# A change to a kernel

A Trainium2 kernel in raw Bass. Each change is traced through the code before it is run; then its result is given, and at the end why.

## The inputs

The reference program's inputs, by name, type and shape:

~~~text
x: float32 [8, 128, 256]
ctx_512: float32 [8, 128, 64]
L0_attn_Wq: float32 [256, 256]
L0_attn_bq: float32 [256]
L0_attn_Wk: float32 [256, 256]
L0_attn_bk: float32 [256]
L0_attn_Wv: float32 [256, 256]
L0_attn_bv: float32 [256]
L0_attn_Wo: float32 [256, 256]
L0_attn_bo: float32 [256]
L0_ffn_gate_w: float32 [8, 256]
L0_ffn_W: float32 [256, 256]
L0_ffn_atoms: float32 [64, 2048]
L0_ffn_expert_atom_weights: float32 [8, 64]
L0_ffn_importance: float32 [8, 2048]
L0_ffn_mask_idx: int32 [2048]
L1_attn_Wq: float32 [256, 256]
L1_attn_Wk: float32 [64, 256]
L1_attn_Wv: float32 [64, 256]
L1_attn_Wo: float32 [256, 256]
L1_xattn_Wq: float32 [256, 256]
L1_xattn_Wkv_expand: float32 [512, 64]
L1_xattn_Wout: float32 [256, 256]
L1_ffn_gate_w: float32 [256, 32]
L1_ffn_w_gate: float32 [32, 256, 176]
L1_ffn_w_up: float32 [32, 256, 176]
L1_ffn_w_down: float32 [32, 176, 256]
L1_ffn_sw_gate: float32 [256, 352]
L1_ffn_sw_up: float32 [256, 352]
L1_ffn_sw_down: float32 [352, 256]
~~~

## The kernel

This version passes the check below. Parts that the changes do not touch are left out, as marked.

~~~python
from contextlib import ExitStack
import numpy as np
# ... lines 3 to 8 stand in the diff
ALU = mybir.AluOpType
ACT = mybir.ActivationFunctionType
AX = mybir.AxisListType
B, S, D = 8, 128, 256
KT = D // 128
# ... lines 14 to 21 stand in the diff
GROUPS, TOP_GROUPS = 4, 2
UNITS = E1 + 2
MH = MI // 2
class Cfg:
    def __init__(self, name, wide, causal, scale, own_kv, project, rope, bias, out):
        self.name, self.causal, self.scale = name, causal, scale
        self.wide = wide
        self.own_kv, self.project, self.rope, self.bias, self.out = own_kv, project, rope, bias, out
        self.quads = 4 if wide else 8
        self.blocks = 16 if wide else 8
        self.kv_heads = 16 if wide else 8
        self.d = 16 if wide else 8
        self.kcols = 4 if wide else 1
# ... lines 35 to 38 left out
def wait_apart(T, eng, sem, value):
    eng.wait_ge(sem, value)
    eng.sem_inc(T.passed, 1)
class Stage:
    def __init__(self, nc, prefix):
        self.nc, self.prefix, self.sems = nc, prefix, []
    def sem(self, name):
        self.sems.append(self.nc.alloc_semaphore(f"{self.prefix}_{name}"))
        return self.sems[-1]
# ... lines 48 to 51 left out
            self.nc.clear_and_free_semaphores(self.sems)
            self.nc.all_engine_barrier()
def attention(nc, cfg, T):
    NQ, d, KVH = cfg.quads, cfg.d, cfg.kv_heads
# ... lines 56 to 62 stand in the diff
        proj_done = sem("proj_done")
# ... lines 64 to 73 stand in the diff
        exp_done = sem("exp_done")
        pv_done = sem("pv_done")
        rec_done = sem("rec_done")
        att_ready = sem("att_ready")
# ... lines 78 to 85 left out
        rstd_done = sem("rstd_done")
        ln_done = sem("ln_done")
        permuted = sem("permuted")
        rope_a = sem("rope_a")
# ... lines 90 to 105 stand in the diff
                if not cfg.own_kv:
# ... lines 107 to 116 stand in the diff
            if isinstance(n, int):
                eng.wait_ge(loaded[par], (n // 2 + 1) * per_load)
            else:
                eng.wait_ge(loaded[par], (n + (2 - par)) * (per_load // 2))
        @block.tensor
        def _(pe):
            def project(n):
                pe.wait_ge(xt_copied, n + 1)
                if not (isinstance(n, int) and n == 0):
                    pe.wait_ge(q_ready, n)
                    pe.wait_ge(k_ready, n)
                if cfg is ATTN0:
                    parts = [(PA[:, 0:512], T.a0_wqk), (PB[:, 0:256], T.a0_wv)]
                elif cfg is ATTN1:
                    parts = [(PA[:, 0:320], T.a1_wqkv[:, :, 0:320]), (PB[:, 0:64], T.a1_wqkv[:, :, 320:384])]
                else:
                    parts = [(PB[:, 0:256], T.x1_wq)]
                    pe.matmul(PA[:, 0:512], T.xT[0:CTX, 256:384], T.x1_wkv[0:CTX, :], start=True, stop=True)
                for out, w in parts:
# ... lines 136 to 162 stand in the diff
                    bank = SB[i % 2]
                    if cfg.causal:
# ... lines 165 to 172 stand in the diff
                if not (isinstance(b, int) and b == 0 and i < 2):
                    pe.wait_ge(exp_done, b * NQ + (i - 1))
                bank = STB[i % 2]
                if cfg.wide:
# ... lines 177 to 187 stand in the diff
                if i == 0:
                    pe.wait_ge(v_copied, b + 1)
                    if not (isinstance(b, int) and b == 0):
                        pe.wait_ge(att_ready, b)
                for j in range(4):
                    h = 4 * i + j
                    kv = h if cfg.wide else i
                    last = pe.matmul(PV[:, h * (d + 1):(h + 1) * (d + 1)], T.pt[i % 2][:, j * 128:(j + 1) * 128],
                                     T.vaug[par][:, kv * (d + 1):(kv + 1) * (d + 1)], start=True, stop=True)
                if i == NQ - 1:
                    last.then_inc(pv_done, 1)
            def project_out(m):
                pe.wait_ge(at_copied, m + 1)
                for j in range(KT):
                    last = pe.matmul(M[:, 0:256], T.atT[:, j * 128:(j + 1) * 128], T.wo[cfg.name][:, j, :],
                                     start=(j == 0), stop=(j == KT - 1))
                last.then_inc(out_done, 1)
# ... lines 205 to 212 stand in the diff
                        last = pe.transpose(M[0:CTX, 256:384], T.cs[1 - par][:], T.ident[:])
                    last.then_inc(xt_done, 1)
                scores(b, par)
                if cfg.out and has_prev:
                    pe.wait_ge(att_ready, b)
                    if has_next:
                        pe.wait_ge(xt_copied, b + 2)
                    else:
                        pe.wait_ge(nm_ready, b)
                    for j in range(KT):
                        last = pe.transpose(M[:, j * 128:(j + 1) * 128], T.att[:, j * 128:(j + 1) * 128], T.ident[:])
                    last.then_inc(at_done, 1)
# ... lines 225 to 231 stand in the diff
                    pe.wait_ge(xt_copied, b + 2)
# ... lines 233 to 246 stand in the diff
                for j in range(KT):
                    last = pe.transpose(M[:, j * 128:(j + 1) * 128], T.xs[0][:, j * 128:(j + 1) * 128], T.ident[:])
                if not cfg.own_kv:
# ... lines 250 to 256 stand in the diff
            with pe.Fori(0, B // 2 - 1) as i:
                iteration(i * 2 + 1, 1, True, True)
                iteration(i * 2 + 2, 0, True, True)
            iteration(B - 1, 1, True, False)
            if cfg.out:
                pe.wait_ge(att_ready, B)
                pe.wait_ge(nm_ready, B)
                for j in range(KT):
                    last = pe.transpose(M[:, j * 128:(j + 1) * 128], T.att[:, j * 128:(j + 1) * 128], T.ident[:])
# ... lines 266 to 268 left out
        def _(act):
            def copy_xt(n):
                act.wait_ge(xt_done, n + 1)
                last = act.activation(T.xT[:, 0:256], M[:, 0:256], ACT.Copy)
                if not cfg.own_kv:
                    last = act.activation(T.xT[0:CTX, 256:384], M[0:CTX, 256:384], ACT.Copy)
                last.then_inc(xt_copied, 1)
            def copy_proj(n, par):
# ... lines 277 to 279 left out
                vout = T.vaug[par][:, 0:KVH * (d + 1)].rearrange("p (h e) -> p h e", e=d + 1)[:, :, 0:d]
                if cfg is ATTN1:
                    act.activation(vout, PB[:, 0:64].rearrange("p (h e) -> p h e", e=d), ACT.Copy).then_inc(v_copied, 1)
                else:
# ... lines 284 to 295 stand in the diff
                if cfg.out and has_prev:
                    act.wait_ge(at_done, b)
                    act.activation(T.atT[:], M[:, 0:256], ACT.Copy).then_inc(at_copied, 1)
# ... lines 299 to 314 stand in the diff
                iteration(i * 2 + 1, 1, True, True)
                iteration(i * 2 + 2, 0, True, True)
            iteration(B - 1, 1, True, False)
            if cfg.out:
                act.wait_ge(at_done, B)
                act.activation(T.atT[:], M[:, 0:256], ACT.Copy).then_inc(at_copied, 1)
        @block.vector
        def _(dve):
            def proj(n, par):
                if cfg is ATTN0:
                    dve.wait_ge(proj_done, n + 1)
                    dve.tensor_tensor(T.qk[:, :], PA[:, 0:512], T.b_qk[:], ALU.add).then_inc(qk_copied, 1)
                    vout = T.vaug[par][:, :].rearrange("p (h e) -> p h e", e=d + 1)[:, :, 0:d]
                    dve.tensor_tensor(vout, PB[:, 0:256].rearrange("p (h e) -> p h e", e=d),
                                      T.b_v[:].rearrange("p (h e) -> p h e", e=d), ALU.add).then_inc(v_copied, 1)
                elif cfg is ATTN1:
                    dve.wait_ge(proj_done, n + 1)
                    src = PA[:, 0:320].rearrange("p (h e) -> p h e", e=d)
                    cos = T.rope[:, 0:8].unsqueeze(1).broadcast_to([128, 40, 8])
# ... lines 334 to 336 left out
                    dve.tensor_tensor(a, src, cos, ALU.mult).then_inc(rope_a, 1)
                    for lo in (0, half):
                        sin = T.rope[:, 8 + lo:8 + lo + half].unsqueeze(1).broadcast_to([128, 40, half])
                        dve.tensor_tensor(r[:, :, lo:lo + half], src[:, :, half - lo:d - lo], sin, ALU.mult).then_inc(rope_a, 1)
                    dve.wait_ge(rope_a, (n + 1) * 3)
                    dve.tensor_tensor(T.qk[:, 0:320], T.rope_a[:, :], T.rope_b[:, :], ALU.add).then_inc(qk_copied, 1)
# ... lines 343 to 358 stand in the diff
                dve.reciprocal(T.rec[:, 0:HEADS], pv[:, :, d]).then_inc(rec_done, 1)
                dve.wait_ge(rec_done, m + 1)
                dve.tensor_tensor(T.att[:, :].rearrange("p (h e) -> p h e", e=d), pv[:, :, 0:d],
                                  T.rec[:, 0:HEADS].unsqueeze(2).broadcast_to([128, HEADS, d]), ALU.mult).then_inc(att_ready, 1)
            def residual(m):
                x = T.x_all[:, bass.ds(m, 1), :].rearrange("p a c -> p (a c)")
                if cfg.out:
# ... lines 366 to 370 left out
                    dve.tensor_tensor(T.res[:], M[:, 0:256], x, ALU.add).then_inc(res_done, 1)
# ... lines 372 to 374 left out
            def norm(m):
# ... lines 376 to 381 left out
                dve.wait_ge(rstd_done, m + 1)
                x = T.x_all[:, bass.ds(m, 1), :].rearrange("p a c -> p (a c)")
                dve.tensor_scalar(x, T.res[:], T.mv[:, 0:1], T.rstd[:], ALU.subtract, ALU.mult).then_inc(ln_done, 1)
            def iteration(b, par, has_prev, has_next):
                if has_prev:
                    normalise(b - 1)
# ... lines 388 to 396 stand in the diff
                    proj(b + 1, 1 - par)
                if has_prev:
# ... lines 399 to 404 stand in the diff
            iteration(0, 0, False, True)
            with dve.Fori(0, B // 2 - 1) as i:
                iteration(i * 2 + 1, 1, True, True)
                iteration(i * 2 + 2, 0, True, True)
            iteration(B - 1, 1, True, False)
            normalise(B - 1)
            residual(B - 1)
# ... lines 412 to 437 stand in the diff
    def __call__(self, name, shape, dt=F32):
        size = int(np.prod(shape[1:])) * (2 if dt == BF16 else 4)
        size = (size + 31) // 32 * 32
        assert self.at + size <= self.end, f"{name} does not fit: {self.at + size} > {self.end}"
        t = self.nc.alloc_sbuf_tensor_at(name, list(shape), dt, offset=self.at)
        self.at += size
# ... lines 444 to 447 left out
    return x_all[:, bass.ds(t, 1), :].rearrange("p a c -> p (a c)")
def ktiles(w):
    return w.rearrange("(k p) n -> p k n", p=128)
def broadcast(v):
# ... lines 452 to 458 stand in the diff
             (T.b_v[:], broadcast(a["L0_attn_bv"])), (T.b_o[:], broadcast(a["L0_attn_bo"])),
             (T.a1_wqkv[:, :, 0:256], ktiles(a["L1_attn_Wq"])), (T.a1_wqkv[:, :, 256:320], ktiles(a["L1_attn_Wk"])),
             (T.a1_wqkv[:, :, 320:384], ktiles(a["L1_attn_Wv"])), (T.a1_wo[:], ktiles(a["L1_attn_Wo"])),
             (T.x1_wq[:], ktiles(a["L1_xattn_Wq"])), (T.x1_wkv[:], a["L1_xattn_Wkv_expand"]),
# ... lines 463 to 465 left out
    with ExitStack() as ctx:
        loaded = ctx.enter_context(nc.semaphore("first_loaded"))
        block = ctx.enter_context(nc.Block())
        @block.sync
        def _(sp):
            for dst, src in loads:
                sp.dma_start(dst, src).then_inc(loaded, 16)
        @block.gpsimd
        def _(pool):
            pool.memset(T.wd[64:128, UNITS - LOW:, :, :].rearrange("p u j n -> p (u j n)"), 0.0).then_inc(T.low_cleared, 1)
        @block.scalar
        def _(act):
            act.wait_ge(T.low_cleared, 1)
# ... lines 479 to 485 stand in the diff
            for i, m in enumerate((T.mask_qk, T.mask_kq)):
                dve.tensor_copy(m[:].rearrange("p (h k) -> p h k", h=4),
                                T.masks[:, i * 128:(i + 1) * 128].unsqueeze(1).broadcast_to([128, 4, 128]))
def ones_beside_v(nc, T, width):
    with ExitStack() as ctx:
        block = ctx.enter_context(nc.Block())
        heads = 16 if width == 17 else 8
        @block.vector
        def _(dve):
            for par in range(2):
                dve.memset(T.vaug[par][:, 0:heads * width].rearrange("p (h e) -> p h e", e=width)[:, :, width - 1], 1.0)
def sparse_experts(nc, a, T, F, banks):
    ST = NS // 128
    with Stage(nc, "m") as stage, ExitStack() as ctx:
        sem = stage.sem
# ... lines 501 to 510 left out
        block = ctx.enter_context(nc.Block())
# ... lines 512 to 514 left out
        def _(sp):
            for dst, src in ((F.eaw[:], a["L0_ffn_expert_atom_weights"]), (F.atoms[:], a["L0_ffn_atoms"]),
                             (F.imp[:], a["importance"]), (F.idx_row[:], broadcast(a["L0_ffn_mask_idx"])),
                             (F.idx_col[:], a["mask_idx_columns"])):
                sp.dma_start(dst, src).then_inc(loaded, 16)
            sp.wait_ge(cleared, 1)
            for j in range(KT):
                sp.dma_start(table[j * 128 * 256:(j + 1) * 128 * 256, :].rearrange("(p r) e -> p (r e)", p=128),
                             F.m_re[:, j, :]).then_inc(zeroed, 16)
            sp.wait_ge(placed, 16 * ST)
            for j in range(KT):
                sp.dma_start(F.m_re[:, j, :], table[j * 128 * 256:(j + 1) * 128 * 256, :]
                             .rearrange("(p r) e -> p (r e)", p=128)).then_inc(back, 16)
        @block.scalar
        def _(eng):
            eng.wait_ge(v, 1)
            eng.activation(F.eaw[:], F.eaw[:], ACT.Exp, bias=F.eawmax[:], accum_out=F.eawsum[:]).then_inc(act, 1)
            eng.activation(F.imp[:], F.imp[:], ACT.Exp, scale=-1.0).then_inc(act, 1)
        @block.tensor
        def _(pe):
            pe.wait_ge(v, 3)
            pe.transpose(bank_t[0:ATOMS, 0:E0], F.eaw[:], T.ident[0:E0, 0:E0]).then_inc(pe_s, 1)
# ... lines 537 to 549 left out
        def _(dve):
# ... lines 551 to 556 left out
            dve.tensor_scalar(F.eaw[:], F.eaw[:], F.eawsum[:], None, ALU.mult).then_inc(v, 1)
# ... lines 558 to 565 left out
            dve.tensor_tensor(F.imp[:], bank_d[:, 0:ST * E0], F.imp[:], ALU.mult).then_inc(v, 1)
            imp = F.imp[:].rearrange("p (t e) -> p t e", e=E0)
            steps = 7
            for part in range(3):
# ... lines 570 to 572 left out
                if part < 2:
                    dve.wait_ge(v, steps)
                    dve.tensor_tensor(imp, imp, F.w3[:, :, part * 8:(part + 1) * 8], ALU.subtract).then_inc(v, 1)
# ... lines 576 to 596 left out
        def _(pool):
# ... lines 598 to 604 left out
def ffn0(nc, T, F, banks):
    STEPS = 12
    with Stage(nc, "f0") as stage, ExitStack() as ctx:
        sem = stage.sem
        loaded = [sem("loaded0"), sem("loaded1")]
        xt_done = sem("xt_done")
# ... lines 611 to 619 left out
        rstd_done = sem("rstd_done")
        block = ctx.enter_context(nc.Block())
        pairs, base, tr = banks[0:4], banks[4], banks[5]
        @block.sync
        def _(sp):
            def load(t, par):
                sp.dma_start(F.xs[par][:], flat(T.x_all, t)).then_inc(loaded[par], 16)
            load(0, 0)
            load(1, 1)
            with sp.Fori(0, B // 2 - 1) as i:
                for par in range(2):
                    sp.wait_ge(xt_done, i * 2 + (par + 1))
                    load(i * 2 + (par + 2), par)
        @block.tensor
        def _(pe):
            def tile(i, par, first):
# ... lines 636 to 639 left out
                for j in range(KT):
                    last = pe.transpose(tr[:, j * 128:(j + 1) * 128], F.xs[par][:, j * 128:(j + 1) * 128], T.ident[:])
                last.then_inc(xt_done, 1)
# ... lines 643 to 658 left out
            with pe.Fori(1, B // 2) as i:
# ... lines 660 to 662 left out
        def _(act):
            with act.Fori(0, B // 2) as i:
                for par in range(2):
                    t = i * 2 + par
                    act.wait_ge(xt_done, t + 1)
                    act.activation(F.xT[par][:], tr[:, 0:256], ACT.Copy).then_inc(xt_copied, 1)
# ... lines 669 to 671 left out
        def _(pool):
            with pool.Fori(0, B) as t:
                pool.wait_ge(var_done, t + 1)
                pool.tensor_tensor(T.rstd[:], T.vare[:], T.half[:], ALU.pow).then_inc(rstd_done, 1)
        @block.vector
        def _(dve):
            with dve.Fori(0, B) as t:
# ... lines 679 to 686 left out
                dve.tensor_tensor(F.wdiff[:], F.top[:, 1:2], F.top[:, 0:1], ALU.subtract).then_inc(step, 1)
# ... lines 688 to 695 left out
                dve.tensor_tensor(F.p1[:], F.p0[:], F.wexp[:], ALU.mult).then_inc(step, 1)
                dve.tensor_scalar(F.rw[:], T.iota[:, 0:E0], F.topf[:, 0:1], F.p0[:], ALU.is_equal, ALU.mult).then_inc(step, 1)
                after(9)
                dve.tensor_scalar(F.rw1[:], T.iota[:, 0:E0], F.topf[:, 1:2], F.p1[:], ALU.is_equal, ALU.mult).then_inc(step, 1)
# ... lines 700 to 704 left out
                for e in range(E0):
# ... lines 706 to 709 left out
                    dve.scalar_tensor_tensor(F.acc[:, (e + 1) % 2, :], pairs[e // 2][:, (e % 2) * 256:(e % 2 + 1) * 256],
                                                   F.rw[:, e:e + 1], F.acc[:, e % 2, :], ALU.mult, ALU.add).then_inc(added, 1)
# ... lines 712 to 718 left out
                dve.wait_ge(rstd_done, t + 1)
                dve.tensor_scalar(x, acc, T.mv[:, 0:1], T.rstd[:], ALU.subtract, ALU.mult).then_inc(step, 1)
def route(nc, a, T, G, banks):
    with Stage(nc, "r") as stage, ExitStack() as ctx:
        sem = stage.sem
        xt_done = sem("xt_done")
# ... lines 725 to 728 left out
        block = ctx.enter_context(nc.Block())
        tr, logits = banks[0:2], banks[2]
        @block.gpsimd
        def _(pool):
            pool.memset(T.wd[64:128, 0:UNITS - LOW, :, :].rearrange("p u j n -> p (u j n)"), 0.0).then_inc(T.high_cleared, 1)
        @block.sync
        def _(sp):
            sp.wait_ge(T.high_cleared, 1)
            T.high_count = load_units(a, T, range(LOW, UNITS), sp, T.high_loaded)
        @block.tensor
        def _(pe):
            for t in range(B):
                if t >= 2:
                    pe.wait_ge(xt_copied, t - 1)
                for j in range(KT):
                    last = pe.transpose(tr[t % 2][:, j * 128:(j + 1) * 128], T.x_all[:, t, j * 128:(j + 1) * 128], T.ident[:])
                last.then_inc(xt_done, 1)
# ... lines 746 to 752 left out
        def _(act):
            for t in range(B):
                act.wait_ge(xt_done, t + 1)
                act.activation(G.xT[:, t, :], tr[t % 2][:, 0:256], ACT.Copy).then_inc(xt_copied, 1)
            act.wait_ge(logits_done, 1)
            act.activation(G.score[:], logits[:, 0:B * E1], ACT.Exp, scale=-1.0).then_inc(exp_done, 1)
        @block.vector
        def _(dve):
# ... lines 761 to 771 left out
            this = G.gmax[:].unsqueeze(3).broadcast_to([128, B, GROUPS, GROUPS])
            other = G.gmax[:].unsqueeze(2).broadcast_to([128, B, GROUPS, GROUPS])
            then(dve.tensor_tensor(G.before[:], other, this, ALU.is_gt))
            then(dve.tensor_tensor(G.tied[:], other, this, ALU.is_equal))
            lower = T.lower[:].rearrange("p (g h) -> p g h", g=GROUPS).unsqueeze(1).broadcast_to([128, B, GROUPS, GROUPS])
            then(dve.tensor_tensor(G.tied[:], G.tied[:], lower, ALU.mult))
# ... lines 778 to 780 left out
            allowed = G.rank[:].unsqueeze(3).broadcast_to([128, B, GROUPS, E1 // GROUPS])
            masked = G.masked[:].rearrange("p (t g e) -> p t g e", t=B, g=GROUPS)
            then(dve.tensor_scalar(G.masked[:], G.score[:], 1.0, None, ALU.add))
            then(dve.tensor_tensor(masked, masked, allowed, ALU.mult))
# ... lines 785 to 789 left out
            experts = T.iota[:, 0:E1].unsqueeze(1).broadcast_to([128, B, E1])
            chosen = G.masked[:].rearrange("p (t e) -> p t e", t=B)
            for k in range(TOP):
                index = G.topf[:, :, k:k + 1].broadcast_to([128, B, E1])
# ... lines 794 to 796 left out
            scores = G.score[:].rearrange("p (t e) -> p t e", t=B)
            then(dve.tensor_tensor(chosen, chosen, scores, ALU.mult))
            then(dve.tensor_reduce(G.total[:], chosen, AX.X, ALU.add))
# ... lines 800 to 806 stand in the diff
    for j in range(KT):
        rows = slice(j * 128, (j + 1) * 128)
        eng.dma_start(T.wgu[:, lo:hi, j, 0:MI], a["L1_ffn_w_gate"][lo:hi, rows, :].rearrange("e p m -> p e m")).then_inc(sem, 16)
        eng.dma_start(T.wgu[:, lo:hi, j, MI:2 * MI], a["L1_ffn_w_up"][lo:hi, rows, :].rearrange("e p m -> p e m")).then_inc(sem, 16)
# ... lines 811 to 820 left out
def experts(nc, a, T, G, banks, out):
    with Stage(nc, "e") as stage, ExitStack() as ctx:
        sem = stage.sem
# ... lines 824 to 832 left out
        rstd_done = sem("rstd_done")
        stored = sem("stored")
        block = ctx.enter_context(nc.Block())
# ... lines 836 to 838 left out
        def _(pool):
            pool.wait_ge(res, 17)
            pool.tensor_tensor(G.rstd[:], G.vare[:], T.half[:, 0:1].broadcast_to([128, B]), ALU.pow).then_inc(rstd_done, 1)
        @block.sync
        def _(sp):
            for t in range(B):
                sp.wait_ge(res, 17 + t + 1)
                sp.dma_start(out[t, :, :], T.x_all[:, t, :]).then_inc(stored, 16)
            sp.wait_ge(stored, 16 * B)
        @block.tensor
        def _(pe):
# ... lines 850 to 857 left out
            def transpose_h(e, t, first=False):
# ... lines 859 to 862 left out
                for j in range(2):
                    last = pe.transpose(tr[t % 2][0:MH, j * 128:(j + 1) * 128], G.h[t % 2][:, j * MH:(j + 1) * MH], T.ident[:])
# ... lines 865 to 892 left out
            with pe.Fori(0, LAST) as e:
# ... lines 894 to 896 left out
        def _(act):
# ... lines 898 to 900 left out
            def copy_ht(e, t):
                act.wait_ge(tr_done, e * B + (t + 1))
                act.activation(G.hT[t % 2][0:MH, :], tr[t % 2][0:MH, 0:256], ACT.Copy).then_inc(ht_ready, 1)
# ... lines 904 to 917 left out
            with act.Fori(0, LAST) as e:
# ... lines 919 to 921 left out
        def _(dve):
            for bank in acc:
                dve.memset(bank[:], 0.0).then_inc(zero, 1)
            for par in range(2):
                dve.memset(G.hT[par][64:128, :], 0.0).then_inc(zero, 1)
            with dve.Fori(0, UNITS) as e:
                for t in range(B):
                    u = e * B + t
                    dve.wait_ge(sil_ready, u + 1)
                    dve.scalar_tensor_tensor(G.h[t % 2][:], gu[t % 2][:, MI:2 * MI],
                                             G.w[:, t, bass.ds(e, 1)], G.sil[t % 2][:], ALU.mult, ALU.mult).then_inc(h_ready, 1)
# ... lines 933 to 943 left out
            dve.wait_ge(rstd_done, 1)
            dve.wait_ge(res, 17)
            for t in range(B):
                dve.tensor_scalar(T.x_all[:, t, :], T.x_all[:, t, :], G.mv[:, t, 0:1], G.rstd[:, t:t + 1],
                                  ALU.subtract, ALU.mult).then_inc(res, 1)
def store(nc, T, out):
    with ExitStack() as c2:
        st = c2.enter_context(nc.semaphore("st"))
        block = c2.enter_context(nc.Block())
        @block.sync
        def _(sp):
            sp.wait_ge(T.low_loaded, T.low_count)
            sp.dma_start(out.rearrange("b p c -> p b c"), T.x_all[:]).then_inc(st, 16)
            sp.wait_ge(st, 16)
STAGES = ("a0", "x0", "f0", "a1", "x1", "f1")
def decoder(nc, a, out):
    with ExitStack() as ctx:
        T, F, G = Tensors(), Tensors(), Tensors()
        banks = [ctx.enter_context(nc.psum_tensor(f"bank{i}", [128, 512], F32)) for i in range(8)]
        T.SB, T.STB, T.PV, T.PA, T.PB, T.M = banks[0:2], banks[2:4], banks[4], banks[5], banks[6], banks[7]
# ... lines 964 to 968 left out
        T.wgu = units("wgu", [128, UNITS, KT, 2 * MI])
        middle = units.at
        T.wd = units("wd", [128, UNITS, 2, D])
        T.x_all = keep("x_all", [128, B, D])
        T.ident = keep("ident", [128, 128])
        T.half = keep("half", [128, 1])
        T.iota = keep("iota", [128, E1])
        T.lower = keep("lower", [128, GROUPS * GROUPS])
        T.f1_gate = keep("f1_gate", [128, KT, E1])
        T.rstd, T.vare = keep("rstd", [128, 1]), keep("vare", [128, 1])
        T.stats, T.mv = keep("stats", [128, 6]), keep("mv", [128, 2])
        kept = keep.at
# ... lines 981 to 985 left out
        G.before, G.tied = keep("g_before", [128, B, GROUPS, GROUPS]), keep("g_tied", [128, B, GROUPS, GROUPS])
# ... lines 987 to 991 left out
        G.stats, G.mv = keep("g_stats", [128, B, 6]), keep("g_mv", [128, B, 2])
        G.vare, G.rstd = keep("g_vare", [128, B]), keep("g_rstd", [128, B])
        shared_start = middle - (UNITS - LOW) * KT * 2 * MI * 4
# ... lines 995 to 1001 stand in the diff
        T.a0_wqk, T.a0_wv, T.a0_wo = early("a0_wqk", [128, KT, 512]), early("a0_wv", [128, KT, 256]), early("a0_wo", [128, KT, 256])
        T.a1_wqkv, T.a1_wo = early("a1_wqkv", [128, KT, 384]), early("a1_wo", [128, KT, 256])
# ... lines 1004 to 1013 stand in the diff
        T.vaug = [at(f"vaug{i}", [128, 16 * 17]) for i in range(2)]
# ... lines 1015 to 1021 stand in the diff
        own = ff.at
        F.m_re = ff("f_m_re", [128, KT, D * E0])
        F.eaw, F.eawmax, F.eawsum = ff("f_eaw", [E0, ATOMS]), ff("f_eawmax", [E0, 1]), ff("f_eawsum", [E0, 1])
# ... lines 1025 to 1031 left out
        F.xs = [own(f"f_xs{i}", [128, D]) for i in range(2)]
# ... lines 1033 to 1037 left out
        T.passed, T.low_loaded, T.low_cleared, T.high_loaded, T.high_cleared = (
            ctx.enter_context(nc.semaphore(n)) for n in ("passed", "low_loaded", "low_cleared", "high_loaded", "high_cleared"))
# ... lines 1040 to 1056 left out
            route(nc, a, T, G, banks)
            experts(nc, a, T, G, banks, out)
        else:
            store(nc, T, out)
# ... lines 1061 to 1079 stand in the diff
              "L1_xattn_Wq", "L1_xattn_Wkv_expand", "L1_xattn_Wout", "L0_ffn_W", "L0_ffn_gate_w")
def layout(inputs):
    a = {k: np.asarray(v) for k, v in inputs.items()}
    for name in TRANSPOSED:
        a[name] = a[name].T
    a["L1_attn_Wq"] = a["L1_attn_Wq"].reshape(8, 4, 8, D).transpose(1, 0, 2, 3).reshape(D, D).T
    a["importance"] = a.pop("L0_ffn_importance").reshape(E0, NS // 128, 128).transpose(2, 1, 0).reshape(128, -1)
    a["mask_idx_columns"] = a["L0_ffn_mask_idx"].reshape(NS // 128, 128).T
    a = {k: np.ascontiguousarray(v) for k, v in a.items()}
    a.update(constants())
    return a
def kernel(**inputs):
# ... lines 1092 to 1095 left out
    aps = {k[3:]: nc.dram_tensor(k, v.shape, mybir.dt.from_np(v.dtype), kind="ExternalInput").ap() for k, v in arrays.items()}
# ... lines 1097 to 1099 left out
~~~

## The check

Each version is built for the chip and then run in the instruction-level simulator with its race detector on. The run must end, and the outputs must be finite and agree with the reference within bounds. A version can fail by a data race, a semaphore race, a deadlock, NaN or inf, wrong values, a read of memory that it has not written, or a refusal by the build. The simulator fills memory that was never written with NaN and refuses most reads of bytes that still belong to an earlier tile.

## Change 1, to the kernel above

~~~diff
--- before.py
+++ after.py
@@ -3,6 +3,7 @@
 import concourse.bass as bass
 from concourse import mybir
 F32 = mybir.dt.float32
+F32R = mybir.dt.float32r
 BF16 = mybir.dt.bfloat16
 I32 = mybir.dt.int32
 U32 = mybir.dt.uint32
@@ -14,8 +15,8 @@
 CTX = 64
 EPS = 1e-5
 HEAD_ROWS = 64
-MAX_ROWS = 8
-ROWS = HEAD_ROWS + MAX_ROWS
+MAX_HI, MAX_LO = 64, 72
+MAX_END = 80
 MASKED = -1e30
 E0, ATOMS, NS = 8, 64, 2048
 E1, TOP, MI = 32, 6, 176
@@ -56,7 +57,6 @@
     HEADS = 16 if cfg.wide else 32
     with Stage(nc, cfg.name) as stage, ExitStack() as ctx:
         sem = stage.sem
-        setup = sem("setup")
         loaded = [sem("loaded0"), sem("loaded1")]
         xt_done = sem("xt_done")
         xt_copied = sem("xt_copied")
@@ -64,10 +64,17 @@
         qk_copied = sem("qk_copied")
         v_copied = sem("v_copied")
         t2_done = sem("t2_done")
+        rounded = sem("rounded")
+        split = sem("split")
         q_ready = sem("q_ready")
+        q_clear = sem("q_clear")
         k_ready = sem("k_ready")
+        k2_ready = sem("k2_ready")
+        ones_set = sem("ones_set")
         s_done = sem("s_done")
         max_done = sem("max_done")
+        nm_hi = sem("nm_hi")
+        nm_split = sem("nm_split")
         nm_done = sem("nm_done")
         nm_ready = sem("nm_ready")
         st_done = sem("st_done")
@@ -90,16 +97,8 @@
         block = ctx.enter_context(nc.Block())
         PA, PB, M, PV = T.PA, T.PB, T.M, T.PV
         SB, STB = T.SB, T.STB
-        q_tm = [T.xs[0], T.xs[1]] if not cfg.project else [T.qk[:, 0:256]] * 2
-        if not cfg.project:
-            k_tm = [T.cs[0], T.cs[1]]
-        else:
-            k_tm = [T.qk[:, 256:512]] * 2
         @block.sync
         def _(sp):
-            rows = T.c_rows16 if cfg.wide else T.c_rows8
-            for par in range(2):
-                sp.dma_start(T.kbd[par][HEAD_ROWS:ROWS, 0:cfg.blocks, :], rows).then_inc(setup, 16)
             def load(n, par):
                 if cfg.project:
                     sp.dma_start(T.xs[par][:], T.x_all[:, bass.ds(n, 1), :].rearrange("p a c -> p (a c)")).then_inc(loaded[par], 16)
@@ -107,10 +106,13 @@
                     sp.dma_start(T.cs[par][:], T.ctx_tiles[bass.ds(n, 1), :, :].rearrange("a p c -> p (a c)")).then_inc(loaded[par], 16)
             load(0, 0)
             load(1, 1)
-            last_read = xt_done if cfg.project else v_copied
             with sp.Fori(1, B // 2) as i:
                 for par in range(2):
-                    sp.wait_ge(last_read, i * 2 + (par - 1))
+                    if cfg.project:
+                        sp.wait_ge(xt_done, i * 2 + (par - 1))
+                    else:
+                        sp.wait_ge(v_copied, i * 2 + (par - 1))
+                        sp.wait_ge(split, i * 2 + (par - 1))
                     load(i * 2 + par, par)
         per_load = 16 if cfg.own_kv or not cfg.project else 32
         def wait_loaded(eng, n, par):
@@ -136,27 +138,26 @@
                     for j in range(KT):
                         last = pe.matmul(out, T.xT[:, j * 128:(j + 1) * 128], w[:, j, :], start=(j == 0), stop=(j == KT - 1))
                 last.then_inc(proj_done, 1)
-            def transpose_qk(n, par):
+            def transpose_qk(n):
+                pe.wait_ge(rounded, n + 1)
+                pe.wait_ge(split, n + 1)
                 if cfg.project:
-                    pe.wait_ge(qk_copied, n + 1)
                     pe.wait_ge(v_copied, n + 1)
-                else:
-                    wait_loaded(pe, n, par)
-                    pe.wait_ge(permuted, n + 1)
-                    if not (isinstance(n, int) and n == 0):
-                        pe.wait_ge(q_ready, n)
-                        pe.wait_ge(k_ready, n)
                 pe.sem_inc(T.passed, 1)
                 for g in range(4):
-                    pe.transpose(PA[0:64, g * 128:(g + 1) * 128], q_tm[par][:, g * 64:(g + 1) * 64], T.ident[:])
+                    pe.transpose(PA[:, g * 128:(g + 1) * 128], T.qs[:, g, :].bitcast(F32), T.ident[:])
                 for c in range(cfg.kcols):
-                    last = pe.transpose(PB[0:64, c * 128:(c + 1) * 128], k_tm[par][:, c * 64:(c + 1) * 64], T.ident[:])
+                    pe.transpose(PB[:, c * 128:(c + 1) * 128], T.ks1[:, c, :].bitcast(F32), T.ident[:])
+                for c in range(cfg.kcols):
+                    last = pe.transpose(M[0:64, c * 128:(c + 1) * 128], T.ks2[:, c, :].bitcast(F32), T.ident[:])
                 last.then_inc(t2_done, 1)
             def scores(b, par):
                 pe.wait_ge(q_ready, b + 1)
+                pe.wait_ge(q_clear, b + 1)
                 pe.wait_ge(k_ready, b + 1)
+                pe.wait_ge(k2_ready, b + 1)
                 if isinstance(b, int) and b == 0:
-                    pe.wait_ge(setup, 32)
+                    pe.wait_ge(ones_set, 2)
                 for i in range(NQ):
                     if not (isinstance(b, int) and b == 0 and i < 2):
                         pe.wait_ge(max_done, b * NQ + (i - 1))
@@ -165,8 +166,8 @@
                         pe.matmul(bank[:, :], T.ident_bf[:], T.mask_qk[:], start=True, stop=False)
                     g = i if cfg.wide else i // 2
                     blocks = slice(4 * i, 4 * i + 4) if cfg.wide else slice(4 * (i % 2), 4 * (i % 2) + 4)
-                    pe.matmul(bank[:, :], T.qaug[par][0:HEAD_ROWS, g, :], T.kbd[par][0:HEAD_ROWS, blocks, :],
-                              start=not cfg.causal, stop=True).then_inc(s_done, 1)
+                    pe.matmul(bank[:, :], T.q1[par][:, g, :], T.kb1[par][:, blocks, :], start=not cfg.causal, stop=False)
+                    pe.matmul(bank[:, :], T.q2[par][:, g, :], T.kb2[par][:, blocks, :], start=False, stop=True).then_inc(s_done, 1)
             def scores_t(b, par, i):
                 if i == 0:
                     pe.wait_ge(nm_ready, b + 1)
@@ -177,11 +178,13 @@
                     for j in range(4):
                         block = bank[:, j * 128:(j + 1) * 128]
                         pe.matmul(block, T.ident_bf[:], T.mask_kq[:, 0:128], start=True, stop=False)
-                        last = pe.matmul(block, T.kbd[par][:, 4 * i + j, :], T.qaug[par][:, i, :], start=False, stop=True)
+                        pe.matmul(block, T.kb1[par][:, 4 * i + j, :], T.q1[par][:, i, :], start=False, stop=False)
+                        last = pe.matmul(block, T.kb2[par][:, 4 * i + j, :], T.q2[par][:, i, :], start=False, stop=True)
                 else:
                     if cfg.causal:
                         pe.matmul(bank[:, :], T.ident_bf[:], T.mask_kq[:], start=True, stop=False)
-                    last = pe.matmul(bank[:, :], T.kbd[par][:, i, :], T.qaug[par][:, :, :], start=not cfg.causal, stop=True)
+                    pe.matmul(bank[:, :], T.kb1[par][:, i, :], T.q1[par][:, :, :], start=not cfg.causal, stop=False)
+                    last = pe.matmul(bank[:, :], T.kb2[par][:, i, :], T.q2[par][:, :, :], start=False, stop=True)
                 last.then_inc(st_done, 1)
             def values(b, par, i):
                 pe.wait_ge(exp_done, b * NQ + (i + 1))
@@ -205,8 +208,7 @@
             def iteration(b, par, has_prev, has_next):
                 if cfg.project and has_next:
                     wait_loaded(pe, b + 1, 1 - par)
-                    if has_prev:
-                        pe.wait_ge(nm_ready, b)
+                    pe.wait_ge(k2_ready, b + 1)
                     for j in range(KT):
                         last = pe.transpose(M[:, j * 128:(j + 1) * 128], T.xs[1 - par][:, j * 128:(j + 1) * 128], T.ident[:])
                     if not cfg.own_kv:
@@ -225,7 +227,7 @@
                     project_out(b - 1)
                 if cfg.project and has_next:
                     project(b + 1)
-                pe.wait_ge(max_done, b * NQ + NQ)
+                pe.wait_ge(nm_split, b + 1)
                 if cfg.out and has_prev:
                     pe.wait_ge(res_done, b)
                 elif cfg.project and has_next:
@@ -233,14 +235,14 @@
                 elif has_prev:
                     pe.wait_ge(nm_ready, b)
                 for g in range(4):
-                    last = pe.transpose(M[0:ROWS, g * 128:(g + 1) * 128], T.nm[:, g, :], T.ident[:])
+                    last = pe.transpose(M[:, g * 128:(g + 1) * 128], T.nm[:, g, :].bitcast(F32), T.ident[:])
                 last.then_inc(nm_done, 1)
                 for i in range(NQ):
                     scores_t(b, par, i)
                     if i >= 1:
                         values(b, par, i - 1)
-                    if i == NQ // 2 - 1 and has_next:
-                        transpose_qk(b + 1, 1 - par)
+                    if i == NQ // 2 and has_next:
+                        transpose_qk(b + 1)
                 values(b, par, NQ - 1)
             if cfg.project:
                 wait_loaded(pe, 0, 0)
@@ -250,7 +252,7 @@
                     last = pe.transpose(M[0:CTX, 256:384], T.cs[0][:], T.ident[:])
                 last.then_inc(xt_done, 1)
                 project(0)
-            transpose_qk(0, 0)
+            transpose_qk(0)
             if cfg.project:
                 pe.wait_ge(xt_copied, 1)
             iteration(0, 0, False, True)
@@ -284,12 +286,33 @@
                     act.activation(T.qk[:, 0:256], PB[:, 0:256], ACT.Copy)
                     act.activation(T.qk[:, 256:512], PA[:, 0:256], ACT.Copy).then_inc(qk_copied, 1)
                     act.activation(vout, PA[:, 256:512].rearrange("p (h e) -> p h e", e=d), ACT.Copy).then_inc(v_copied, 1)
-            def copy_q(n, par):
-                act.wait_ge(t2_done, n + 1)
-                act.activation(T.qaug[par][0:HEAD_ROWS, :, :].rearrange("p g q -> p (g q)"), PA[0:HEAD_ROWS, :], ACT.Copy).then_inc(q_ready, 1)
+            def round_qk(n, par):
+                if cfg.project:
+                    act.wait_ge(qk_copied, n + 1)
+                    k = T.qk[:, 256:256 + 64 * cfg.kcols]
+                else:
+                    act.wait_ge(permuted, n + 1)
+                    wait_loaded(act, n, par)
+                    k = T.cs[par][:, :]
+                if not (isinstance(n, int) and n == 0):
+                    act.wait_ge(t2_done, n)
+                act.activation(T.qs[:, :, 0:64], T.qk[:, 0:256].rearrange("p (g c) -> p g c", g=4), ACT.Copy)
+                k3 = k.rearrange("p (c e) -> p c e", e=64)
+                act.activation(T.ks1[:, 0:cfg.kcols, 0:64], k3, ACT.Copy)
+                act.activation(T.ks1[:, 0:cfg.kcols, 64:128], k3, ACT.Copy).then_inc(rounded, 1)
                 if not cfg.project:
                     vout = T.vaug[par][:, 0:KVH * (d + 1)].rearrange("p (h e) -> p h e", e=d + 1)[:, :, 0:d]
                     act.activation(vout, T.cs[par][:, :].rearrange("p (h e) -> p h e", e=d), ACT.Copy).then_inc(v_copied, 1)
+            def copy_q(n, par):
+                act.wait_ge(t2_done, n + 1)
+                act.activation(T.q1[par][:, :, :].rearrange("p g q -> p (g q)"), PA[:, :], ACT.Copy)
+                act.activation(T.q2[par][0:64, :, :].rearrange("p g q -> p (g q)"), PA[0:64, :], ACT.Copy).then_inc(q_ready, 1)
+                if cfg.wide:
+                    out = T.kb2[par][0:64, :, :].rearrange("p (c j) k -> p c j k", j=4)
+                    for j in range(4):
+                        last = act.activation(out[:, :, j, :], M[0:64, :].rearrange("p (c k) -> p c k", c=4), ACT.Copy,
+                                              scale=T.blockmask[0:64, 8 + j:9 + j])
+                    last.then_inc(k2_ready, 1)
             def iteration(b, par, has_prev, has_next):
                 if cfg.project and has_next:
                     copy_xt(b + 1)
@@ -299,16 +322,19 @@
                 if cfg.project and has_next:
                     copy_proj(b + 1, 1 - par)
                 act.wait_ge(nm_done, b + 1)
-                act.activation(T.qaug[par][HEAD_ROWS:ROWS, :, :].rearrange("p g q -> p (g q)"),
-                               M[HEAD_ROWS:ROWS, :], ACT.Copy).then_inc(nm_ready, 1)
+                act.activation(T.q2[par][MAX_HI:MAX_END, :, :].rearrange("p g q -> p (g q)"),
+                               M[MAX_HI:MAX_END, :], ACT.Copy).then_inc(nm_ready, 1)
+                if has_next:
+                    round_qk(b + 1, 1 - par)
                 for i in range(NQ):
                     act.wait_ge(st_done, b * NQ + (i + 1))
                     act.activation(T.pt[i % 2][:, :], STB[i % 2][:, :], ACT.Exp, scale=cfg.scale).then_inc(exp_done, 1)
-                    if i == NQ // 2 - 1 and has_next:
+                    if i == NQ // 2 and has_next:
                         copy_q(b + 1, 1 - par)
             if cfg.project:
                 copy_xt(0)
                 copy_proj(0, 0)
+            round_qk(0, 0)
             copy_q(0, 0)
             iteration(0, 0, False, True)
             with act.Fori(0, B // 2 - 1) as i:
@@ -343,16 +369,16 @@
             def keys(n, par):
                 dve.wait_ge(t2_done, n + 1)
                 if cfg.wide:
-                    out = T.kbd[par][0:HEAD_ROWS, :, :].rearrange("p (c j) k -> p c j k", j=4)
+                    out = T.kb1[par][:, :, :].rearrange("p (c j) k -> p c j k", j=4)
                     for j in range(4):
-                        last = dve.tensor_scalar(out[:, :, j, :], PB[0:HEAD_ROWS, :].rearrange("p (c k) -> p c k", c=4),
-                                                 T.blockmask[0:HEAD_ROWS, 8 + j:9 + j], None, ALU.mult)
+                        last = dve.tensor_scalar(out[:, :, j, :], PB[:, :].rearrange("p (c k) -> p c k", c=4),
+                                                 T.blockmask[:, 8 + j:9 + j], None, ALU.mult)
                     last.then_inc(k_ready, 1)
                 else:
-                    dve.tensor_tensor(T.kbd[par][0:HEAD_ROWS, 0:8, :],
-                                      PB[0:HEAD_ROWS, 0:128].unsqueeze(1).broadcast_to([HEAD_ROWS, 8, 128]),
-                                      T.blockmask[0:HEAD_ROWS, 0:8].unsqueeze(2).broadcast_to([HEAD_ROWS, 8, 128]),
-                                      ALU.mult).then_inc(k_ready, 1)
+                    for rows, out, bank, ready in ((128, T.kb1[par], PB, k_ready), (64, T.kb2[par], M, k2_ready)):
+                        dve.tensor_tensor(out[0:rows, 0:8, :], bank[0:rows, 0:128].unsqueeze(1).broadcast_to([rows, 8, 128]),
+                                          T.blockmask[0:rows, 0:8].unsqueeze(2).broadcast_to([rows, 8, 128]),
+                                          ALU.mult).then_inc(ready, 1)
             def normalise(m):
                 dve.wait_ge(pv_done, m + 1)
                 pv = PV[:, 0:HEADS * (d + 1)].rearrange("p (h e) -> p h e", e=d + 1)
@@ -388,9 +414,15 @@
                 for i in range(NQ):
                     dve.wait_ge(s_done, b * NQ + (i + 1))
                     g = i if cfg.wide else i // 2
-                    at = HEAD_ROWS + (0 if cfg.wide else 4 * (i % 2))
-                    dve.tensor_reduce(T.nm[:, g, at:at + 4], SB[i % 2][:, :].rearrange("p (h k) -> p h k", h=4),
+                    at = 0 if cfg.wide else 4 * (i % 2)
+                    dve.tensor_reduce(T.nmf[:, g, at:at + 4], SB[i % 2][:, :].rearrange("p (h k) -> p h k", h=4),
                                       AX.X, ALU.max, negate=True).then_inc(max_done, 1)
+                n = 4 if cfg.wide else 8
+                dve.wait_ge(max_done, b * NQ + NQ)
+                dve.tensor_copy(T.nm[:, :, MAX_HI:MAX_HI + n], T.nmf[:, :, 0:n]).then_inc(nm_hi, 1)
+                dve.wait_ge(nm_hi, b + 1)
+                dve.tensor_tensor(T.nm[:, :, MAX_LO:MAX_LO + n], T.nmf[:, :, 0:n], T.nm[:, :, MAX_HI:MAX_HI + n].bitcast(F32),
+                                  ALU.subtract).then_inc(nm_split, 1)
                 if has_prev:
                     residual(b - 1)
                 if cfg.project and has_next:
@@ -399,6 +431,9 @@
                     norm(b - 1)
                 if has_next:
                     keys(b + 1, 1 - par)
+            blocks = T.onerows[64:128, 8:24] if cfg.wide else T.onerows[64:128, 0:8]
+            for par in range(2):
+                dve.tensor_copy(T.kb2[par][64:128, 0:cfg.blocks, :], blocks.unsqueeze(2).broadcast_to([64, cfg.blocks, 128])).then_inc(ones_set, 1)
             if cfg.project:
                 proj(0, 0)
             keys(0, 0)
@@ -412,26 +447,50 @@
             norm(B - 1)
         @block.gpsimd
         def _(pool):
-            def permute(n, par):
-                pool.tensor_copy(T.xs[par][:, :].rearrange("p (g v d) -> p g v d", g=4, d=8),
+            def permute(n):
+                if not (isinstance(n, int) and n == 0):
+                    pool.wait_ge(rounded, n)
+                    pool.wait_ge(split, n)
+                pool.tensor_copy(T.qk[:, 0:256].rearrange("p (g v d) -> p g v d", g=4, d=8),
                                  T.x_all[:, bass.ds(n, 1), :].rearrange("p a (v g d) -> p (a g) v d", g=4, d=8)
                                  ).then_inc(permuted, 1)
+            def low_parts(n, par):
+                pool.wait_ge(rounded, n + 1)
+                k = T.qk[:, 256:256 + 64 * cfg.kcols] if cfg.project else T.cs[par][:, :]
+                pool.tensor_tensor(T.qs[:, :, 64:128], T.qk[:, 0:256].rearrange("p (g c) -> p g c", g=4),
+                                   T.qs[:, :, 0:64].bitcast(F32), ALU.subtract)
+                pool.tensor_tensor(T.ks2[:, 0:cfg.kcols, :], k.rearrange("p (c e) -> p c e", e=64),
+                                   T.ks1[:, 0:cfg.kcols, 0:64].bitcast(F32), ALU.subtract).then_inc(split, 1)
+            def clear(n, par, after_rstd):
+                pool.wait_ge(t2_done, n + 1)
+                pool.wait_ge(split, n + 1)
+                if after_rstd:
+                    pool.wait_ge(rstd_done, n - 1)
+                pool.sem_inc(T.passed, 1)
+                pool.memset(T.q2[par][64:128, :, :].bitcast(F32), 0.0).then_inc(q_clear, 1)
             def rstd(m):
                 pool.wait_ge(var_done, m + 1)
                 pool.tensor_tensor(T.rstd[:], T.vare[:], T.half[:], ALU.pow).then_inc(rstd_done, 1)
-            if cfg.project:
-                with pool.Fori(0, B) as m:
-                    rstd(m)
-            else:
-                permute(0, 0)
-                permute(1, 1)
-                with pool.Fori(0, B // 2 - 1) as i:
-                    for par in range(2):
-                        pool.wait_ge(t2_done, i * 2 + (par + 1))
-                        permute(i * 2 + (par + 2), par)
-                        rstd(i * 2 + par)
-                rstd(B - 2)
-                rstd(B - 1)
+            def iteration(b, par, has_prev, has_next):
+                pool.wait_ge(q_clear, b + 1)
+                if has_next:
+                    if not cfg.project:
+                        permute(b + 1)
+                    low_parts(b + 1, 1 - par)
+                if has_prev:
+                    rstd(b - 1)
+                if has_next:
+                    clear(b + 1, 1 - par, has_prev)
+            if not cfg.project:
+                permute(0)
+            low_parts(0, 0)
+            clear(0, 0, False)
+            iteration(0, 0, False, True)
+            with pool.Fori(0, B // 2 - 1) as i:
+                iteration(i * 2 + 1, 1, True, True)
+                iteration(i * 2 + 2, 0, True, True)
+            iteration(B - 1, 1, True, False)
+            rstd(B - 1)
 class Memory:
     def __init__(self, nc, start, end):
         self.nc, self.at, self.end = nc, start, end
@@ -452,7 +511,7 @@
     return v.rearrange("(a n) -> a n", a=1).broadcast_to([128, v.shape[0]])
 def load_first(nc, a, T):
     loads = [(T.x_all[:], a["x"].rearrange("b p c -> p b c")), (T.ident[:], a["ident"]),
-             (T.masks[:], a["masks"]), (T.blockmask[:], a["blockmask"]), (T.rope[:], a["rope"]),
+             (T.masks[:], a["masks"]), (T.blockmask[:], a["blockmask"]), (T.rope[:], a["rope"]), (T.onerows[:], a["onerows"]),
              (T.a0_wqk[:, :, 0:256], ktiles(a["L0_attn_Wq"])), (T.a0_wqk[:, :, 256:512], ktiles(a["L0_attn_Wk"])),
              (T.a0_wv[:], ktiles(a["L0_attn_Wv"])), (T.a0_wo[:], ktiles(a["L0_attn_Wo"])),
              (T.b_qk[:, 0:256], broadcast(a["L0_attn_bq"])), (T.b_qk[:, 256:512], broadcast(a["L0_attn_bk"])),
@@ -479,7 +538,7 @@
             T.low_count = load_units(a, T, range(LOW), act, T.low_loaded)
         @block.vector
         def _(dve):
-            dve.memset(T.nm[:], 0.0)
+            dve.memset(T.nm[:].bitcast(F32), 0.0)
             dve.memset(T.half[:], -0.5)
             dve.wait_ge(loaded, 16 * len(loads))
             dve.tensor_copy(T.ident_bf[:], T.ident[:])
@@ -800,7 +859,7 @@
             then(dve.reciprocal(G.total[:], G.total[:]))
             then(dve.tensor_tensor(G.w[:, :, 0:E1], chosen, G.total[:].unsqueeze(2).broadcast_to([128, B, E1]), ALU.mult))
             dve.memset(G.w[:, :, E1:UNITS], 1.0)
-LOW = 20
+LOW = 18
 def load_units(a, T, units, eng, sem):
     lo, hi = units.start, min(units.stop, E1)
     n = hi - lo
@@ -995,7 +1054,8 @@
         shared_end = middle + (UNITS - LOW) * 2 * D * 4
         early = Memory(nc, kept, end - weights)
         at = Memory(nc, shared_start, shared_end)
-        T.masks, T.blockmask, T.rope = early("masks", [128, 256]), early("blockmask", [64, 12]), early("rope", [128, 16])
+        T.masks, T.blockmask, T.rope = early("masks", [128, 256]), early("blockmask", [128, 12]), early("rope", [128, 16])
+        T.onerows = early("onerows", [128, 24])
         T.ident_bf = early("ident_bf", [128, 128], BF16)
         T.mask_qk, T.mask_kq = early("mask_qk", [128, 512], BF16), early("mask_kq", [128, 512], BF16)
         T.b_qk, T.b_v, T.b_o = early("b_qk", [128, 512]), early("b_v", [128, 256]), early("b_o", [128, 256])
@@ -1004,10 +1064,11 @@
         T.x1_wq, T.x1_wkv, T.x1_wo = early("x1_wq", [128, KT, 256]), early("x1_wkv", [CTX, 512]), early("x1_wo", [128, KT, 256])
         T.wo = {"a0": T.a0_wo, "a1": T.a1_wo, "x1": T.x1_wo}
         T.f0_wg = early("f0_wg", [128, KT, 264])
-        T.nm = at("nm", [128, 4, ROWS])
+        T.nm, T.nmf = at("nm", [128, 4, 128], F32R), at("nmf", [128, 4, 8])
         ff = Memory(nc, at.at, shared_end)
-        T.kbd = [at(f"kbd{i}", [ROWS, 16, 128]) for i in range(2)]
-        T.qaug = [at(f"qaug{i}", [ROWS, 4, 128]) for i in range(2)]
+        T.kb1, T.kb2 = ([at(f"{n}_{i}", [128, 16, 128], F32R) for i in range(2)] for n in ("kb1", "kb2"))
+        T.q1, T.q2 = ([at(f"{n}_{i}", [128, 4, 128], F32R) for i in range(2)] for n in ("q1", "q2"))
+        T.qs, T.ks1, T.ks2 = at("qs", [128, 4, 128], F32R), at("ks1", [128, 4, 128], F32R), at("ks2", [128, 4, 64], F32R)
         T.pt = [at(f"pt{i}", [128, 512]) for i in range(2)]
         T.xs = [at(f"xs{i}", [128, D]) for i in range(2)]
         T.cs = [at(f"cs{i}", [128, CTX]) for i in range(2)]
@@ -1015,7 +1076,7 @@
         T.xT, T.qk = at("xT", [128, 384]), at("qk", [128, 512])
         T.att, T.atT, T.rec, T.res, T.xb = at("att", [128, D]), at("atT", [128, D]), at("rec", [128, 32]), at("res", [128, D]), at("xb", [128, D])
         T.rope_a, T.rope_b = at("rope_a", [128, 320]), at("rope_b", [128, 320])
-        T.ctx_tiles, T.c_rows16, T.c_rows8 = a["ctx_512"], a["rows16"], a["rows8"]
+        T.ctx_tiles = a["ctx_512"]
         ST = NS // 128
         F.table = nc.dram_tensor("sparse_table", [D * D, E0], F32).ap()
         F.m = ff("f_m", [128, KT, E0, D])
@@ -1061,19 +1122,20 @@
 def constants():
     q, k = np.arange(128)[:, None], np.arange(128)[None, :]
     masks = np.concatenate([np.where(k > q, MASKED, 0.0), np.where(q > k, MASKED, 0.0)], 1).astype(np.float32)
-    row = np.arange(64)[:, None]
+    row = np.arange(128)[:, None] % 64
     blockmask = np.concatenate([row // 8 == np.arange(8), row // 16 == np.arange(4)], 1).astype(np.float32)
-    rows8 = np.repeat(np.eye(8, dtype=np.float32), 128, 1).reshape(8, 8, 128)
-    rows16 = np.zeros((8, 4, 4, 128), np.float32)
-    for j in range(4):
-        rows16[j, :, j, :] = 1.0
+    onerows = np.zeros((128, 24), np.float32)
+    for j in range(8):
+        onerows[[MAX_HI + j, MAX_LO + j], j] = 1.0
+        if j < 4:
+            onerows[[[MAX_HI + j], [MAX_LO + j]], 8 + j + 4 * np.arange(4)] = 1.0
     freq = (1.0 / 10000.0 ** (np.arange(0, 8, 2, dtype=np.float32) / 8)).astype(np.float32)
     ang = np.arange(128, dtype=np.float32)[:, None] * freq[None, :]
     cos, sin = np.cos(ang), np.sin(ang)
     rope = np.concatenate([cos, cos, -sin, sin], 1).astype(np.float32)
     g = np.arange(GROUPS)
     return {"ident": np.eye(128, dtype=np.float32), "masks": masks, "blockmask": blockmask,
-            "rows8": rows8, "rows16": rows16.reshape(8, 16, 128), "rope": rope,
+            "onerows": onerows, "rope": rope,
             "iota": np.arange(E1, dtype=np.float32),
             "lower": (g[None, :] < g[:, None]).astype(np.float32).reshape(-1)}
 TRANSPOSED = ("L0_attn_Wq", "L0_attn_Wk", "L0_attn_Wv", "L0_attn_Wo", "L1_attn_Wk", "L1_attn_Wv", "L1_attn_Wo",
~~~

### Trace

1. Hunks in order.
- `F32R` is added. `MAX_HI, MAX_LO = 64, 72` and `MAX_END = 80` replace `ROWS`.
- Semaphores: `setup` goes; `rounded`, `split`, `q_clear`, `k2_ready`, `ones_set`, `nm_hi`, `nm_split` arrive.
- SP: the constant-row DMAs go; without `project`, `load` waits on `v_copied` and `split`.
- PE: `transpose_qk` reads `qs`, `ks1`, `ks2` into PA, PB and M; scores use two F32R matmuls; its place moves to `i == NQ // 2`.
- ACT: `round_qk` is new; `copy_q` fills `q1`, `q2` and, when wide, `kb2`.
- DVE: keys fill `kb1` (and `kb2` when narrow); maxima go to `nmf`, then hi and lo into `nm`.
- Pool: `permute` now writes `T.qk`; `low_parts`, `clear` and `iteration` are new.
- Setup: `onerows`, a 128-row `blockmask`, `LOW` 20 to 18, new tensors, new constants.

2. Arithmetic. `qs[:, g, 0:64]` is the rounded q and `64:128` its remainder, so transposing gives `q1` rows 0:64 hi and 64:128 lo. `ks1` holds k hi twice. Then `q1·kb1` = qhi·khi + qlo·khi, and `q2·kb2` on rows 0:64 = qhi·klo. Only lo·lo is dropped. `row = np.arange(128)[:, None] % 64` repeats the block mask for both halves. This agrees.

3. Maximum rows. Narrow block j has ones at rows 64+j and 72+j; wide column 8+4c+j has them for j<4. `nm` writes columns 64:64+n and 72:72+n, whose sum is the negated maximum. Could columns 68:72 and 76:80 left by a narrow stage spoil a later wide one? The wide `onerows` are zero on those rows, and the stale values are finite. Columns never written after setup are zero by `dve.memset(T.nm[:].bitcast(F32), 0.0)`. `ff` begins after `nm` and `nmf`, so F tensors do not cover them.

4. First score pass. It multiplies all 128 rows of `q2`, so rows 64:128 must be zero. `clear` writes them, PE waits `q_clear, b + 1`, and ACT overwrites 64:80 only after `nm_done, b + 1`, which PE raises after that wait. `kb2[64:128]` comes from DVE; two increments meet `ones_set, 2`, and only rows 0:64 are rewritten later.

5. Bank M, now also holding k lo. `transpose_qk(b+1)` writes M at i=2 (wide) or i=4 (narrow); `scores_t(b, par, 0)` has already waited `nm_ready, b + 1`, so the old maxima are read. Reuse in iteration b+1: the x transposes wait `k2_ready, b + 1` with the new b, and `scores` waits the same count. At startup `project(0)` waits `xt_copied` 1 before M is rewritten. The removed `nm_ready, b` there is covered by `scores_t` of the preceding iteration.

6. PA and PB. The no-project branch loses its waits on `q_ready, n` and `k_ready, n`. With n=b+1, `scores(b)` waited both for b+1 = n earlier on PE. With `project`, `project(n)` waits both, and `transpose_qk` waits `rounded` and `v_copied`, so the projection results have been read out. Closed. No two engines share a bank then: ACT reads PA, DVE reads PB, and M goes to one of them per configuration.

7. `qs`, `ks1`, `ks2` reuse. `round_qk(n)` waits `t2_done, n`; those transposes of n-1 waited `split, n`, so Pool's reads have ended too. Pool writes low parts after `rounded, n + 1`. The Trainium skill (TensorE page) states that MATMULs start and complete in program order, so the increment on the last transpose covers the others.

8. `T.qk` reuse. Without projection, `permute(n)` waits `rounded, n` and `split, n`, and ACT waits `permuted, n + 1`. With projection, PE's `q_ready, n` implies `t2_done` n, hence `rounded` and `split`. For x1, ACT reads its own copy after `qk_copied`. Does one increment on the second `low_parts` instruction cover the first? The GPSIMD page says each core finishes its share of one instruction before the next and completion joins all eight; all accesses stay in their own partitions, so yes.

9. `cs` and `vaug`. `load(2)` waits counts 1 on `v_copied` and `split` (i=1, par 0); `load(7)` waits 6. Both `ks1` reads and the v read precede `v_copied` on ACT. `vaug[par]` is now written earlier, in `round_qk(n)`: are `values(n-2)` over? `t2_done, n` alone would not show it, as that increment falls mid-iteration. But ACT waited `nm_done` n in iteration n-1, after every matmul of iteration n-2. Closed by that wait.

10. Double buffers. `keys(b+1)`, `copy_q` and `clear(b+1)` write slot 1-par after `t2_done` b+2, issued in PE iteration b; the last reads of that slot were in iteration b-1. `nm` is rewritten after the next `s_done`, which follows `nm_done` on PE. The DVE read of the hi part waits `nm_hi`, and the copy from `nmf` waits `max_done`, so the same-engine read-after-write warning is met.

11. Deadlock test, start: `permute(0)`, `round_qk(0)`, `low_parts(0)`, `transpose_qk(0)`, then `copy_q`, `keys` and `clear`. PE reaches `scores(0)`. No cycle.
Middle, b=3: DVE finishes maxima and `nm_split` 4, residual(2), proj(4), then norm(2) needs `rstd_done` 3. Pool gives it after `low_parts(4)`, which needs `rounded` 5. ACT gives that after `nm_done` 4 and `qk_copied` or `permuted` 5, all ahead of norm(2). Pool then clears after `t2_done` 5. PE gets there after st 0..NQ/2 and values up to NQ/2-1; ACT's `copy_q` stands after exp NQ/2, so the needed exps exist.
Last: `iteration(7)` waits `q_clear` 8 (eight clears), runs rstd(6), then rstd(7). Eight in all. In `clear(4)`, `rstd_done, n - 1` is 3, as counted.

12. Space. `at` spans 16·(2816+2048) = 77824 bytes. Sum: nm+nmf 2176; kb 32768; q1, q2 8192; qs, ks1, ks2 5120; pt 4096; xs 2048; cs 512; vaug 2176; xT and qk 3584; att to xb 4224; rope 2560. Total 67456; it fits. `early` grows by only 96 bytes for `onerows`, as `blockmask` keeps its free size. Its slack cannot be formed, because the lines that set `end` and `weights` are left out. The index mapping of `wd` under `LOW` = 18 is also in left-out lines of `load_units`; the printed memset ranges use `LOW` symbolically.

13. Operand legality. Pool touches SBUF only. ACT and DVE take one PSUM tensor each, with partition starts 0 or 64. PSUM outputs stay within 512 columns. F32R operands are written by ACT, DVE or Pool as F32R outputs, save the zeros of `q2` and `nm`, written as `.bitcast(F32)`. Would the builder demand a rounded producer there? The Trainium skill does not say; zero is exact in either form, so values are unaffected. The Copy with a per-partition scale matches the ScalarE page's pointer scale, `blockmask[0:64]` being aligned with M's rows.

14. Forecast. No printed line yields a race, a cycle or a wrong value. The riskiest new access is k lo parked in M, closed by `pe.wait_ge(k2_ready, b + 1)` and the earlier `nm_ready`. The remaining doubt is a build refusal over F32R zeros or the unseen `early` slack. A pass is the likelier result.

Verdict before the run: it passes the check (chance of passing: 76 in 100).

### Result

The version passed the check.

## Why change 1 passed

A near version failed with a data race:

~~~text
RaceCondition: Serialization hazard (Pool instruction with Q7 core 4 writing SBUF partitions 64-79 then Pool instruction with Q7 core 0 writing SBUF partitions 64-79): the earlier instruction is Pool instruction #15 and engine Pool is only synchronized with Pool instructions through #14 when the current instruction issues; two Q7 cores both reading, or both writing, the same 16 SBUF partitions at the same time can corrupt data and hang the Pool engine (seen on trn2 hardware). Make the Pool engine wait for the earlier instruction's completion before it issues the current one.
Earlier instruction:
[cut]
~~~

From that version to this one:

~~~diff
--- before.py
+++ after.py
@@ -462,6 +462,10 @@
                 pool.tensor_tensor(T.ks2[:, 0:cfg.kcols, :], k.rearrange("p (c e) -> p c e", e=64),
                                    T.ks1[:, 0:cfg.kcols, 0:64].bitcast(F32), ALU.subtract).then_inc(split, 1)
-            def clear(n, par):
+            def clear(n, par, after_rstd):
                 pool.wait_ge(t2_done, n + 1)
+                pool.wait_ge(split, n + 1)
+                if after_rstd:
+                    pool.wait_ge(rstd_done, n - 1)
+                pool.sem_inc(T.passed, 1)
                 pool.memset(T.q2[par][64:128, :, :].bitcast(F32), 0.0).then_inc(q_clear, 1)
             def rstd(m):
@@ -469,4 +473,5 @@
                 pool.tensor_tensor(T.rstd[:], T.vare[:], T.half[:], ALU.pow).then_inc(rstd_done, 1)
             def iteration(b, par, has_prev, has_next):
+                pool.wait_ge(q_clear, b + 1)
                 if has_next:
                     if not cfg.project:
@@ -476,9 +481,9 @@
                     rstd(b - 1)
                 if has_next:
-                    clear(b + 1, 1 - par)
+                    clear(b + 1, 1 - par, has_prev)
             if not cfg.project:
                 permute(0)
             low_parts(0, 0)
-            clear(0, 0)
+            clear(0, 0, False)
             iteration(0, 0, False, True)
             with pool.Fori(0, B // 2 - 1) as i:
~~~

The delicate place is Pool, where instructions on all 128 partitions alternate with `pool.memset(T.q2[par][64:128, :, :].bitcast(F32), 0.0)`. Q7 cores are counted from the operand's start partition. In that memset core 0 serves partitions 64-79; in an instruction that starts at partition 0, core 4 does.

The rule comes from the message: two cores may not both write, or both read, the same 16 partitions at once, so the earlier instruction must complete first. The GPSIMD page supports it, since consecutive Pool instructions are no barrier between cores. Different buffers do not help.

The near version's message has core 4, then core 0, on partitions 64-79: a full-width writer, then the memset. The earlier one is likely the `ALU.pow` of `rstd(b - 1)`, issued just before `clear`. `low_parts` was already covered there: `t2_done` follows PE's `pe.wait_ge(split, n + 1)`. Nothing made Pool wait for `rstd_done`.

Now `pool.wait_ge(rstd_done, n - 1)` does: `clear(4)` waits 3, the count after `rstd(2)`. `pool.wait_ge(split, n + 1)` makes the other wait direct. `pool.wait_ge(q_clear, b + 1)` holds back the reverse pair, memset then full-width work; that pair alone was not run.

On a chip. No chip run of this version is shown, and a pass in the simulator leaves that open.

The trace in hindsight. The forecast was right, but no step decided it on the real risk. Step 4 treats `clear` only against PE and ACT; step 8 asks about Q7 cores only within `low_parts`, whose operands all start at partition 0; step 11 recounts `rstd_done` (3 for `clear(4)`) only for deadlock. The memset's start at partition 64 is never set against the full-width Pool instructions, and step 14 names bank M as the riskiest access instead.

The sums in step 12 recount to 77824 and 67456 bytes.

The pass settles, for build and simulator, the doubts over F32R zeros in step 13 and over `early` space and the `wd` mapping in step 12, which rested on left-out lines.

To carry over. When a change adds a Pool instruction whose operand starts at partition 64 beside Pool instructions that start at 0, check in both directions that Pool waits for the earlier one's completion, even if they touch different buffers.
